# A change to a kernel

A Trainium2 kernel in Tile for eight cores. Each change is traced through the code before it is run; then its result is given, and at the end why.

## The inputs

From the reference program:

~~~python
kernel_name = 'mk_conv_seq_d1_conv_nhwc256_f00ea6'
~~~

The reference program's inputs, by name, type and shape, before any split over the cores:

~~~text
x: bfloat16 [16, 64, 64, 256]
L0_conv_qkv_w: bfloat16 [256, 768]
L0_conv_qkv_b: bfloat16 [768]
L0_conv_proj_w: bfloat16 [256, 256]
L0_conv_proj_b: bfloat16 [256]
L0_conv_n1_w: bfloat16 [256]
L0_conv_n1_b: bfloat16 [256]
L0_conv_n2_w: bfloat16 [256]
L0_conv_n2_b: bfloat16 [256]
L0_conv_mlp_w1: bfloat16 [256, 512]
L0_conv_mlp_b1: bfloat16 [512]
L0_conv_mlp_w2: bfloat16 [512, 256]
L0_conv_mlp_b2: bfloat16 [256]
~~~

## The kernel

This version passes the check below.

~~~python
import numpy as np
import concourse.bass as bass
import concourse.tile as tile
from concourse import mybir
from concourse.libnrt import ArmIdentity
from concourse.kernels.custom_comms.operand import get_peer_info
BF = mybir.dt.bfloat16
F32 = mybir.dt.float32
U16 = mybir.dt.uint16
ACT = mybir.ActivationFunctionType
ALU = mybir.AluOpType
POOL = mybir.EngineType.Pool
SP = mybir.EngineType.SP
NARM = 512
Q0 = [0, 9, 18, 27, 36, 45, 54]
QN = [9, 9, 9, 9, 9, 9, 10]
K0 = [0, 8, 17, 26, 35, 44, 53]
STYPE = [0, 1, 1, 1, 1, 1, 2]
SCALE = 32 ** -0.5
BIG = -30000.0
def input_shard_spec():
    return {"x": (("core_a", "core_b", "hbm"), None, None, None)}
def _rel(s, i):
    return min(max(i - 1, 0), 61) - K0[s]
def _mask_tables():
    left = np.zeros((128, 128), np.float32)
    for r in range(9):
        for a in range(11):
            for b in range(11):
                if not (r <= a <= r + 2):
                    left[r, a * 11 + b] = BIG
                if not (r <= b <= r + 2):
                    left[9 + r, a * 11 + b] = BIG
    offs = {}
    cols = []
    o = 0
    for ty, s in ((0, 0), (1, 1), (2, 6)):
        for blk in range(7):
            offs[(ty, blk)] = o
            for i in range(Q0[s], Q0[s] + QN[s]):
                for j in range(Q0[blk], Q0[blk] + QN[blk]):
                    v = np.zeros(32, np.float32)
                    v[_rel(s, i)] = 1.0
                    v[9 + _rel(blk, j)] = 1.0
                    cols.append(v)
                    o += 1
    right = np.stack(cols, axis=1)
    l4 = np.zeros((128, 128), np.float32)
    r4 = np.zeros((128, o), np.float32)
    for g in range(4):
        l4[32 * g:32 * g + 32] = left[:32]
        r4[32 * g:32 * g + 32] = right
    return l4, r4, offs, o
def kernel(tc, ins, outs):
    nc = tc.nc
    I = {k.replace("L0_conv_", ""): v for k, v in ins.items()}
    x2d = I["x"].rearrange("b h w c -> (b h w) c")
    out2d = outs[0].rearrange("b h w c -> (b h w) c")
    l4, r4, moffs, mtot = _mask_tables()
    l4_d = nc.inline_tensor(l4, name="mask_left")
    r4_d = nc.inline_tensor(r4, name="mask_right")
    eye_d = nc.inline_tensor(np.eye(128, dtype=np.float32), name="eye128")
    log2pa = {}
    for k in range(NARM):
        a = ArmIdentity(k, n=NARM)
        log2pa[(a.node_id_4, a.logical)] = a.pa
    from contextlib import ExitStack
    es = ExitStack()
    with es:
        sb = lambda name, bufs: es.enter_context(tc.sbuf_pool(name=name, bufs=bufs))
        es.enter_context(tc.manual_schedule(engines={mybir.EngineType.Activation, mybir.EngineType.PE}))
        cp = sb("const", 1)
        xp = sb("xp", 16)
        hp = sb("hp", 2)
        h2p = sb("h2p", 4)
        qkp = sb("qkp", 2)
        wp_ = sb("wp_", 2)
        vp = sb("vp", 2)
        pp = sb("pp", 2)
        rp = sb("rp", 2)
        tp = sb("tp", 2)
        up = sb("up", 3)
        gp = sb("gp", 4)
        op = sb("op", 2)
        sp = sb("sp", 2)
        psS = es.enter_context(tc.psum_pool(name="psS", bufs=1))
        psO = es.enter_context(tc.psum_pool(name="psO", bufs=1))
        psW = es.enter_context(tc.psum_pool(name="psW", bufs=3))
        xT = [[xp.tile([128, 2, 512], BF, name=f"xT{i}_{j}", tag="xT") for j in range(8)] for i in range(2)]
        def load(img):
            for j in range(8):
                nc.sync.dma_start_transpose(xT[img][j][:], x2d[img * 4096 + j * 512: img * 4096 + (j + 1) * 512, :])
        def const(shape, dt, name):
            return cp.tile(shape, dt, name=name)
        wqkv_raw = gp.tile([128, 2, 768], BF, name="wqkv_raw", tag="G")
        w1_raw = gp.tile([128, 2, 512], BF, name="w1_raw", tag="G")
        wqkv = const([128, 2, 768], BF, "wqkv")
        wp = const([128, 2, 256], BF, "wp")
        w1 = const([128, 2, 512], BF, "w1")
        w2 = const([128, 4, 256], BF, "w2")
        vecs = const([128, 18], BF, "vecs")
        vecf = const([128, 18], F32, "vecf")
        b1c = const([128, 4], BF, "b1c")
        b2b = const([128, 2, 256], BF, "b2b")
        ident = const([128, 128], BF, "ident")
        ml = const([128, 128], BF, "ml")
        mr = const([128, mtot], BF, "mr")
        ones = const([128, 32], BF, "ones")
        qkb = const([128, 2], F32, "qkb")
        pbe = const([128, 2], F32, "pbe")
        b1e = const([128, 4], F32, "b1e")
        vbb = const([128, 2], BF, "vbb")
        SET = "natural_log_exp_and_others"
        def load(img, js):
            for j in js:
                nc.sync.dma_start_transpose(xT[img][j][:], x2d[img * 4096 + j * 512: img * 4096 + (j + 1) * 512, :])
        load(0, range(2))
        nc.scalar.preload_act_table_set(SET)
        with nc.allow_non_contiguous_dma("small vectors"):
            vec = lambda nm, c, n, q: q.dma_start(vecs[:, c:c + n], I[nm].rearrange("(m p) -> p m", p=128))
            nc.scalar.dma_start(wqkv_raw[:], I["qkv_w"].rearrange("(k p) m -> p k m", p=128))
            vec("n1_w", 0, 2, nc.scalar)
            vec("n1_b", 2, 2, nc.scalar)
            vec("qkv_b", 8, 6, nc.scalar)
            load(0, range(2, 4))
            nc.gpsimd.dma_start(ml[:], l4_d[:])
            nc.gpsimd.dma_start(mr[:], r4_d[:])
            load(0, range(4, 8))
            vec("n2_w", 4, 2, nc.gpsimd)
            vec("n2_b", 6, 2, nc.gpsimd)
            vec("proj_b", 14, 2, nc.gpsimd)
            nc.gpsimd.dma_start(ident[:], eye_d[:])
            nc.sync.dma_start(wp[:], I["proj_w"].rearrange("(k p) m -> p k m", p=128))
            nc.sync.dma_start(w1_raw[:], I["mlp_w1"].rearrange("(k p) m -> p k m", p=128))
            nc.sync.dma_start(w2[:], I["mlp_w2"].rearrange("(k p) m -> p k m", p=128))
            nc.sync.dma_start(b1c[:], I["mlp_b1"].rearrange("(m p) -> p m", p=128))
            for t in range(2):
                nc.sync.dma_start(b2b[:, t, :], I["mlp_b2"][:].partition_broadcast(128))
        load(1, range(8))
        nc.vector.memset(ones[:], 1.0)
        def fold0():
            nc.vector.tensor_copy(vecf[:, 0:4], vecs[:, 0:4])
            nc.vector.tensor_copy(vecf[:, 8:14], vecs[:, 8:14])
            for k in range(2):
                nc.vector.tensor_scalar(wqkv[:, k, :], wqkv_raw[:, k, :], vecf[:, k:k + 1], None, op0=ALU.mult)
        def fold_bias(dst, w, m, src, add):
            pb = psW.tile([128, 512], F32, name="pw", tag="w")
            for k in range(2):
                nc.tensor.matmul(pb[:, 0:1], w[:, k, m * 128:(m + 1) * 128], src[k], start=(k == 0), stop=(k == 1))
            nc.vector.tensor_tensor(dst, pb[:, 0:1], add, op=ALU.add)
        def fold1():
            n1b = [vecs[:, 2 + k:3 + k] for k in range(2)]
            for m in range(2):
                fold_bias(qkb[:, m:m + 1], wqkv_raw, m, n1b, vecf[:, 8 + m:9 + m])
            for m in range(2):
                fold_bias(vbb[:, m:m + 1], wqkv_raw, 4 + m, n1b, vecf[:, 12 + m:13 + m])
        def fold2():
            nc.vector.tensor_copy(vecf[:, 4:8], vecs[:, 4:8])
            nc.vector.tensor_copy(vecf[:, 14:16], vecs[:, 14:16])
            for k in range(2):
                nc.vector.tensor_scalar(w1[:, k, :], w1_raw[:, k, :], vecf[:, 4 + k:5 + k], None, op0=ALU.mult)
            for m in range(2):
                fold_bias(pbe[:, m:m + 1], wp, m, [vbb[:, k:k + 1] for k in range(2)], vecf[:, 14 + m:15 + m])
            for m in range(4):
                fold_bias(b1e[:, m:m + 1], w1_raw, m, [vecs[:, 6 + k:7 + k] for k in range(2)], b1c[:, m:m + 1])
        class Asinh:
            def __init__(self, dst, src, before=None, eng=None):
                self.dst, self.src, self.before = dst, src, before
                self.eng = eng or nc.gpsimd
            def prep(self):
                if self.before:
                    self.before()
                self.u = up.tile([128, 2, 512], F32, name="u", tag="u")
                self.eng.tensor_tensor(self.u[:], self.src[:], self.src[:], op=ALU.mult)
            def ln(self):
                nc.scalar.activation(self.u[:], self.u[:], ACT.Ln, bias=1.0)
            def p1(self):
                self.ln()
                self.root()
            def root(self):
                u, x = self.u, self.src
                nc.scalar.activation(u[:], u[:], ACT.Exp, scale=0.5)
                sg = tp.tile([128, 2, 512], BF, name="sg", tag="sg")
                nc.vector.tensor_scalar(sg[:].bitcast(U16), x[:].bitcast(U16), 0x7FFF, None, op0=ALU.bitwise_and)
                nc.vector.tensor_tensor(u[:], sg[:], u[:], op=ALU.add)
            def p2(self):
                u, x = self.u, self.src
                sg = tp.tile([128, 2, 512], BF, name="sn", tag="sn", bufs=3)
                d = self.dst
                L = tp.tile([128, 2, 512], BF, name="L", tag="L")
                nc.scalar.activation(L[:], u[:], ACT.Ln)
                nc.vector.tensor_scalar(sg[:].bitcast(U16), x[:].bitcast(U16), 0x8000, 0x3F80, op0=ALU.bitwise_and, op1=ALU.bitwise_or)
                v = lambda t: t[:].rearrange("p k (r c) -> p k r c", c=64)
                self.eng.tensor_tensor(d, v(L), v(sg), op=ALU.mult)
        big = lambda nm: hp.tile([128, 64, 2, 64], BF, name=nm, tag="h")
        h1 = [big("h1")] * 2
        A = [big("A")] * 2
        H2 = {}
        G = {}
        def a1(img, j, eng=None):
            return Asinh(h1[img][:, 8 * j:8 * j + 8].rearrange("p r k c -> p k r c"), xT[img][j], eng=eng)
        def proj(img, j):
            for m in range(2):
                ps = psW.tile([128, 512], F32, name="pw", tag="w")
                for hh in range(2):
                    nc.tensor.matmul(ps[:].rearrange("p (r c) -> p r c", c=64), wp[:, hh, m * 128:(m + 1) * 128],
                                     A[img][:, 8 * j:8 * j + 8, hh, :], start=(hh == 0), stop=(hh == 1))
                xt = xT[img][j]
                nc.vector.scalar_tensor_tensor(xt[:, m, :], ps[:], pbe[:, m:m + 1], xt[:, m, :], op0=ALU.add, op1=ALU.add)
        def a2(img, j, eng=None):
            H2[img, j] = h = h2p.tile([128, 2, 512], BF, name=f"h2_{img}_{j}", tag="h2")
            return Asinh(h[:].rearrange("p k (r c) -> p k r c", c=64), xT[img][j], before=lambda: proj(img, j), eng=eng)
        def qkv(img, s):
            hv = h1[img]
            Kt = qkp.tile([128, 2, 7, 121], BF, name="Kt", tag="K")
            Qt = qkp.tile([128, 2, 640], BF, name="Qt", tag="Q")
            Vt = vp.tile([128, 7, 256], BF, name="Vt", tag="V")
            Wt = wp_.tile([128, 2, 7, 121], BF, name="Wt", tag="W")
            work = []
            def window(b):
                nc.gpsimd.tensor_copy(Wt[:, :, b, :].rearrange("p k (r c) -> p k r c", c=11),
                                      hv[:, K0[s]:K0[s] + 11, :, K0[b]:K0[b] + 11].rearrange("p r k c -> p k r c"))
            def kproj(hh, b0, nb):
                ps = psW.tile([128, 512], F32, name="pw", tag="w")
                for k in range(2):
                    nc.tensor.matmul(ps[:, :nb * 121], wqkv[:, k, (2 + hh) * 128:(3 + hh) * 128],
                                     Wt[:, k, b0:b0 + nb, :].rearrange("p b t -> p (b t)"), start=(k == 0), stop=(k == 1))
                nc.vector.tensor_copy(Kt[:, hh, b0:b0 + nb, :].rearrange("p b t -> p (b t)"), ps[:, :nb * 121])
            def qproj(hh, r0, nr):
                ps = psW.tile([128, 512], F32, name="pw", tag="w")
                for k in range(2):
                    nc.tensor.matmul(ps[:, :nr * 64].rearrange("p (r c) -> p r c", c=64), wqkv[:, k, hh * 128:(hh + 1) * 128],
                                     hv[:, Q0[s] + r0:Q0[s] + r0 + nr, k, :], start=(k == 0), stop=(k == 1))
                nc.vector.tensor_scalar(Qt[:, hh, r0 * 64:(r0 + nr) * 64], ps[:, :nr * 64], qkb[:, hh:hh + 1], None, op0=ALU.add)
            def vproj(b0, nb):
                ps = psW.tile([128, 512], F32, name="pw", tag="w")
                for b in range(nb):
                    for k in range(2):
                        nc.tensor.matmul(ps[:121, b * 256:(b + 1) * 256], Wt[:, k, b0 + b, :], wqkv[:, k, 512:768], start=(k == 0), stop=(k == 1))
                nc.vector.tensor_copy(Vt[:121, b0:b0 + nb, :], ps[:121, :nb * 256].rearrange("p (b c) -> p b c", b=nb))
            def w4():
                for b in range(7):
                    window(b)
            n2 = QN[s] - 5
            work = [w4,
                    lambda: (qproj(0, 0, 5), qproj(0, 5, n2)),
                    lambda: (qproj(1, 0, 5), qproj(1, 5, n2)),
                    lambda: (kproj(0, 0, 4), kproj(0, 4, 3)),
                    lambda: (vproj(0, 2), vproj(2, 2)),
                    lambda: (vproj(4, 2), vproj(6, 1)),
                    lambda: (kproj(1, 0, 4), kproj(1, 4, 3))]
            return (Qt, Kt, Vt), work
        class HG:
            def __init__(self, img, s, blocks, hhs, QKV):
                self.img, self.s, self.blocks, self.hhs = img, s, blocks, hhs
                self.Qt, self.Kt, self.Vt = QKV
                self.nr = QN[s]
                self.offs, o = {}, 0
                for b in blocks:
                    self.offs[b] = o
                    o += self.nr * QN[b]
                self.n = o
                self.m = o * len(hhs)
            def at(self, t, hh, g, lo, n):
                o = self.hhs.index(hh) * self.n + lo
                return t[:121, g, o:o + n]
            def scores(self):
                n, nr, offs = self.n, self.nr, self.offs
                mo = moffs[(STYPE[self.s], self.blocks[0])]
                Qv = self.Qt[:].rearrange("p h (r c) -> p h r c", c=64)
                self.S = S = psS.tile([128, 4, 512], F32, name="S", tag="S")
                for hh in self.hhs:
                    for g in range(4):
                        nc.tensor.matmul(self.at(S, hh, g, 0, n), ml[32 * g:32 * g + 18, :121], mr[32 * g:32 * g + 18, mo:mo + n],
                                         start=True, stop=False, tile_position=(32 * g, 0))
                    for b in self.blocks:
                        w = QN[b]
                        for g in range(4):
                            nc.tensor.matmul(self.at(S, hh, g, offs[b], nr * w),
                                             self.Kt[32 * g:32 * g + 32, hh, b, :],
                                             Qv[32 * g:32 * g + 32, hh, 0:nr, Q0[b]:Q0[b] + w],
                                             start=False, stop=(b == self.blocks[-1]), tile_position=(32 * g, 0))
            def exp(self):
                self.P = P = pp.tile([128, 4, 243], BF, name="P", tag="P")
                nc.scalar.activation(P[:121, :, :self.m], self.S[:121, :, :self.m], ACT.Exp, scale=SCALE)
            def pv(self):
                n, nr, offs, P = self.n, self.nr, self.offs, self.P
                self.O = O = psO.tile([128, 512], F32, name="O", tag="O")
                for e, hh in enumerate(self.hhs):
                    for g in range(4):
                        nc.tensor.matmul(O[32 * g:32 * g + 32, 256 + e * n:256 + e * n + n], ones[:121, :32], self.at(P, hh, g, 0, n),
                                         start=True, stop=True, tile_position=(0, 32 * g))
                for e, hh in enumerate(self.hhs):
                    for b in self.blocks:
                        w = QN[b]
                        for g in range(4):
                            nc.tensor.matmul(O[32 * g:32 * g + 32, e * n + offs[b]:e * n + offs[b] + nr * w],
                                             self.Vt[:121, b, hh * 128 + 32 * g:hh * 128 + 32 * g + 32],
                                             self.at(P, hh, g, offs[b], nr * w),
                                             start=True, stop=True, tile_position=(0, 32 * g))
            def norm_ln(self):
                n = self.n * len(self.hhs)
                self.r = rp.tile([128, 256], F32, name="r", tag="r")
                nc.scalar.activation(self.r[:, :n], self.O[:, 256:256 + n], ACT.Ln)
            def norm(self):
                self.norm_ln()
                self.norm_out()
            def norm_out(self):
                n, nr, s, O, r = self.n * len(self.hhs), self.nr, self.s, self.O, self.r
                nc.scalar.activation(r[:, :n], r[:, :n], ACT.Exp, scale=-1.0)
                rows = A[self.img][:, Q0[s]:Q0[s] + nr]
                b0, w = self.blocks[0], QN[self.blocks[0]]
                if len(self.hhs) == 2:
                    dst = rows[:, :, :, Q0[b0]:Q0[b0] + w].rearrange("p r h c -> p h r c")
                    src = lambda t: t[:, :n].rearrange("p (h r c) -> p h r c", h=2, c=w)
                else:
                    nb = len(self.blocks)
                    dst = rows[:, :, self.hhs[0], Q0[b0]:Q0[b0] + nb * w].rearrange("p r (b c) -> p b r c", c=w)
                    src = lambda t: t[:, :n].rearrange("p (b r c) -> p b r c", b=nb, c=w)
                nc.vector.tensor_tensor(dst, src(O), src(r), op=ALU.mult)
        def head_groups(img, s, QKV):
            step = 3 if QN[s] == 9 else 2
            out = [HG(img, s, list(range(b, b + step)), [hh], QKV) for hh in range(2) for b in range(0, 6, step)]
            return out + [HG(img, s, [6], [0, 1], QKV)]
        def mlp1(img, j):
            g = gp.tile([128, 4, 512], BF, name="G", tag="G")
            h2 = H2[img, j]
            for m in range(4):
                if m == 3:
                    ps = psO.tile([128, 512], F32, name="O", tag="O")
                else:
                    ps = psW.tile([128, 512], F32, name="pw", tag="w")
                for k in range(2):
                    nc.tensor.matmul(ps[:], w1[:, k, m * 128:(m + 1) * 128], h2[:, k, :], start=(k == 0), stop=(k == 1))
                nc.scalar.activation(g[:, m, :], ps[:], ACT.Gelu, bias=b1e[:, m:m + 1])
            G[img, j] = g
        def gelu_batch(img, js):
            nc.scalar.preload_act_table_set("gelu_and_others")
            for j in js:
                mlp1(img, j)
            nc.scalar.preload_act_table_set(SET)
        left = [16]
        opened = []
        OT = {}
        def open_send():
            st = sp.tile([128, 7, 1024], BF, name="st", tag="st")
            cm = tc.collective(replica_groups=[list(range(8))], shared_outs=[st[:]], sems=1, alternate_barrier_sems=True)
            opened.append((cm, cm.__enter__(), st))
        def mlp2(img, j, i):
            if i == 0:
                open_send()
                OT[img, j] = op.tile([128, 1024], BF, name="ot", tag="ot")
            ot = OT[img, j]
            g, xt = G[img, j], xT[img][j]
            ps = psW.tile([128, 512], F32, name="pw", tag="w")
            for t in range(2):
                tt = 2 * i + t
                for k in range(4):
                    nc.tensor.matmul(ps[:, t * 256:(t + 1) * 256], g[:, k, tt::4], w2[:, k, :], start=(k == 0), stop=False)
                for c in range(2):
                    nc.tensor.matmul(ps[:, t * 256 + c * 128:t * 256 + (c + 1) * 128],
                                     xt[:, c, tt::4], ident[:], start=False, stop=(c == 1))
            nc.vector.tensor_tensor(ot[:, i * 512:(i + 1) * 512], ps[:], b2b[:].rearrange("p t c -> p (t c)"), op=ALU.add)
            if i == 1:
                send(img, j * 512, ot)
        def send(img, tok, ot):
            dst = lambda q: out2d[(q * 2 + img) * 4096 + tok:(q * 2 + img) * 4096 + tok + 512, :].rearrange("(p t) c -> p (t c)", t=4)
            cm, cc, st = opened.pop()
            sem = cc.sems[0]
            for arm in tc.SwitchCoreId([POOL, SP], n=NARM):
                r = arm.logical % 8
                base = arm.logical - r
                root = log2pa[(arm.node_id_4, base)]
                if r != 0:
                    pi = get_peer_info(arm.pa, root)
                    cc.remote_dma(st[:, r - 1, :], ot[:], remote_sem=sem, pid=pi.peer_pid,
                                  routing_id=pi.peer_routing_id, dma_engine_mask=pi.peer_dma_mask)
                else:
                    tot = sum(bin(get_peer_info(log2pa[(arm.node_id_4, base + q)], arm.pa).peer_dma_mask).count("1") for q in range(1, 8))
                    cc.wait_entry_barrier(synchronizes=[st[:]])
                    cc.wait_inc(sem, tot, acquire=[st[:]])
                    nc.sync.dma_start(dst(0), ot[:])
                    for q in range(1, 8):
                        nc.sync.dma_start(dst(q), st[:, q - 1, :])
            cm.__exit__(None, None, None)
        au = [a1(0, j, nc.vector) for j in range(4)]
        au[0].prep()
        au[0].p1()
        au[1].prep()
        au[1].p1()
        au[0].p2()
        au[1].p2()
        fold0()
        fold1()
        nxt, work = qkv(0, 0)
        for w in work[:4]:
            w()
        au[2].prep()
        au[2].p1()
        au[3].prep()
        au[3].p1()
        cur = head_groups(0, 0, nxt)
        cur[0].scores()
        for w in work[4:]:
            w()
        au[2].p2()
        plan_a2 = {1 + j: [(0, j)] for j in range(6)}
        plan_a2[7] = [(0, 6), (0, 7)]
        for j in range(6):
            plan_a2[8 + j] = [(1, j)]
        gelu_after = {4: (0, range(0, 4)), 7: (0, range(4, 8)), 10: (1, range(0, 3)), 12: (1, range(3, 5))}
        pcs = []
        prev = None
        pend = au[3]
        ahead = a1(0, 4)
        ahead.prep()
        for g in range(14):
            img, s = divmod(g, 7)
            if g == 1:
                fold2()
            after, wq = [], []
            if g + 1 < 14:
                nxt, work = qkv(*divmod(g + 1, 7))
                work[0]()
                wq = work[1:]
                after = head_groups(*divmod(g + 1, 7), nxt)
            N = len(cur)
            pos = [0, 1, 2, 3, 4] if N == 5 else [0, 1, 3, 4, 6]
            fills = [[] for _ in range(N)]
            mine = [a2(i, j) for i, j in plan_a2.get(g, [])]
            u1, ahead = ahead, None
            if u1:
                fills[pos[0]] += [u1.ln, u1.root]
            if pend:
                fills[pos[1]].append(pend.p2)
            pend = None
            if len(mine) == 2:
                fills[pos[2]] += [mine[0].ln, mine[0].root]
                fills[pos[3]] += [u1.p2, mine[1].ln, mine[1].root]
                fills[pos[4]].append(mine[0].p2)
                pend = mine[1]
            else:
                if u1:
                    fills[pos[2]].append(u1.p2)
                if mine:
                    fills[pos[3]] += [mine[0].ln, mine[0].root]
                    pend = mine[0]
            wslots = [[] for _ in range(N)]
            for i, w in enumerate(wq):
                wslots[i * (N - 1) // len(wq)].append(w)
            quota = -(-len(pcs) // (min([b for b in gelu_after if b >= g], default=13) - g + 1))
            for i in range(N):
                hg = cur[i]
                hg.exp()
                if i + 1 < N:
                    cur[i + 1].scores()
                elif after:
                    after[0].scores()
                if prev:
                    prev.norm_ln()
                if i == pos[2] and len(mine) == 2:
                    mine[1].prep()
                if prev and fills[i]:
                    fills[i].pop(0)()
                if prev:
                    prev.norm_out()
                for f in fills[i]:
                    f()
                for w in wslots[i][:1]:
                    w()
                hg.pv()
                prev = hg
                for w in wslots[i][1:]:
                    w()
                if i == pos[0] and mine:
                    mine[0].prep()
                if pcs and quota > 0 and (i > 0 or quota >= N):
                    mlp2(*pcs.pop(0))
                    quota -= 1
                if i == N - 1 and g < 11:
                    ahead = a1((g + 5) // 8, (g + 5) % 8)
                    ahead.prep()
            cur = after
            if g in gelu_after or g == 13:
                prev.norm()
                prev = None
            if g in gelu_after:
                if pend:
                    pend.p2()
                pend = None
                im, js = gelu_after[g]
                gelu_batch(im, js)
                pcs += [(im, j, i) for j in js for i in range(2)]
        tail = [a2(1, 6, nc.vector), a2(1, 7, nc.vector)]
        tail[0].prep()
        pend.p2()
        tail[0].ln()
        tail[1].prep()
        tail[0].root()
        tail[1].ln()
        while pcs:
            mlp2(*pcs.pop(0))
        tail[1].root()
        tail[0].p2()
        tail[1].p2()
        nc.scalar.preload_act_table_set("gelu_and_others")
        mlp1(1, 5)
        mlp1(1, 6)
        mlp2(1, 5, 0)
        mlp2(1, 5, 1)
        mlp1(1, 7)
        for j in (6, 7):
            for i in range(2):
                mlp2(1, j, i)
~~~

## The check

Each version is built for the chip and then run in the instruction-level simulator with its race detector on. The run must end, and the outputs must be finite and agree with the reference within bounds. A version can fail by a data race, a semaphore race, a deadlock, NaN or inf, wrong values, a read of memory that it has not written, or a refusal by the build. The simulator fills memory that was never written with NaN and refuses most reads of bytes that still belong to an earlier tile. Tile gives a tile its slot at its first write; tiles of one tag take their slots in the order in which the code first writes them, while other ready work may be reordered; a deadlock over slots is found when the kernel is built.

## Change 1, to the kernel above

~~~diff
--- before.py
+++ after.py
@@ -71,16 +71,17 @@
         es.enter_context(tc.manual_schedule(engines={mybir.EngineType.Activation, mybir.EngineType.PE}))
         cp = sb("const", 1)
         xp = sb("xp", 16)
-        hp = sb("hp", 2)
+        hp = sb("hp", 1)
+        h1p = sb("h1p", 3)
         h2p = sb("h2p", 4)
         qkp = sb("qkp", 2)
-        wp_ = sb("wp_", 2)
         vp = sb("vp", 2)
+        dp = es.enter_context(tc.tile_pool(name="dp", bufs=1, space=bass.MemoryType.DRAM))
         pp = sb("pp", 2)
         rp = sb("rp", 2)
         tp = sb("tp", 2)
         up = sb("up", 3)
-        gp = sb("gp", 4)
+        gp = sb("gp", 3)
         op = sb("op", 2)
         sp = sb("sp", 2)
         psS = es.enter_context(tc.psum_pool(name="psS", bufs=1))
@@ -192,13 +193,16 @@
                 nc.vector.tensor_scalar(sg[:].bitcast(U16), x[:].bitcast(U16), 0x8000, 0x3F80, op0=ALU.bitwise_and, op1=ALU.bitwise_or)
                 v = lambda t: t[:].rearrange("p k (r c) -> p k r c", c=64)
                 self.eng.tensor_tensor(d, v(L), v(sg), op=ALU.mult)
-        big = lambda nm: hp.tile([128, 64, 2, 64], BF, name=nm, tag="h")
-        h1 = [big("h1")] * 2
+        big = lambda nm: hp.tile([128, 64, 2, 64], BF, name=nm)
+        Qi, Ki = big("Qi"), big("Ki")
+        H1 = {}
+        Vd = [dp.tile([4096, 256], BF, name=f"Vd{i}") for i in range(2)]
         A = [big("A")] * 2
         H2 = {}
         G = {}
         def a1(img, j, eng=None):
-            return Asinh(h1[img][:, 8 * j:8 * j + 8].rearrange("p r k c -> p k r c"), xT[img][j], eng=eng)
+            H1[img, j] = h = h1p.tile([128, 2, 512], BF, name="h1", tag="h1")
+            return Asinh(h[:].rearrange("p k (r c) -> p k r c", c=64), xT[img][j], eng=eng)
         def proj(img, j):
             for m in range(2):
                 ps = psW.tile([128, 512], F32, name="pw", tag="w")
@@ -210,50 +214,44 @@
         def a2(img, j, eng=None):
             H2[img, j] = h = h2p.tile([128, 2, 512], BF, name=f"h2_{img}_{j}", tag="h2")
             return Asinh(h[:].rearrange("p k (r c) -> p k r c", c=64), xT[img][j], before=lambda: proj(img, j), eng=eng)
-        def qkv(img, s):
-            hv = h1[img]
-            Kt = qkp.tile([128, 2, 7, 121], BF, name="Kt", tag="K")
-            Qt = qkp.tile([128, 2, 640], BF, name="Qt", tag="Q")
-            Vt = vp.tile([128, 7, 256], BF, name="Vt", tag="V")
-            Wt = wp_.tile([128, 2, 7, 121], BF, name="Wt", tag="W")
-            work = []
-            def window(b):
-                nc.gpsimd.tensor_copy(Wt[:, :, b, :].rearrange("p k (r c) -> p k r c", c=11),
-                                      hv[:, K0[s]:K0[s] + 11, :, K0[b]:K0[b] + 11].rearrange("p r k c -> p k r c"))
-            def kproj(hh, b0, nb):
+        def qkv(img, j):
+            h = H1[img, j]
+            Vst = vp.tile([128, 4, 256], BF, name="Vst", tag="Vst")
+            def vproj(i):
+                ps = psW.tile([128, 512], F32, name="pw", tag="w")
+                for t in range(2):
+                    for k in range(2):
+                        nc.tensor.matmul(ps[:, t * 256:(t + 1) * 256], h[:, k, (2 * i + t) * 128:(2 * i + t + 1) * 128],
+                                         wqkv[:, k, 512:768], start=(k == 0), stop=(k == 1))
+                nc.vector.tensor_copy(Vst[:, 2 * i:2 * i + 2, :], ps[:].rearrange("p (t c) -> p t c", t=2))
+                if i == 1:
+                    nc.sync.dma_start(Vd[img][j * 512:(j + 1) * 512, :].rearrange("(t p) c -> p t c", p=128), Vst[:])
+            def proj_to(dst, m, bias):
                 ps = psW.tile([128, 512], F32, name="pw", tag="w")
                 for k in range(2):
-                    nc.tensor.matmul(ps[:, :nb * 121], wqkv[:, k, (2 + hh) * 128:(3 + hh) * 128],
-                                     Wt[:, k, b0:b0 + nb, :].rearrange("p b t -> p (b t)"), start=(k == 0), stop=(k == 1))
-                nc.vector.tensor_copy(Kt[:, hh, b0:b0 + nb, :].rearrange("p b t -> p (b t)"), ps[:, :nb * 121])
-            def qproj(hh, r0, nr):
-                ps = psW.tile([128, 512], F32, name="pw", tag="w")
-                for k in range(2):
-                    nc.tensor.matmul(ps[:, :nr * 64].rearrange("p (r c) -> p r c", c=64), wqkv[:, k, hh * 128:(hh + 1) * 128],
-                                     hv[:, Q0[s] + r0:Q0[s] + r0 + nr, k, :], start=(k == 0), stop=(k == 1))
-                nc.vector.tensor_scalar(Qt[:, hh, r0 * 64:(r0 + nr) * 64], ps[:, :nr * 64], qkb[:, hh:hh + 1], None, op0=ALU.add)
-            def vproj(b0, nb):
-                ps = psW.tile([128, 512], F32, name="pw", tag="w")
-                for b in range(nb):
-                    for k in range(2):
-                        nc.tensor.matmul(ps[:121, b * 256:(b + 1) * 256], Wt[:, k, b0 + b, :], wqkv[:, k, 512:768], start=(k == 0), stop=(k == 1))
-                nc.vector.tensor_copy(Vt[:121, b0:b0 + nb, :], ps[:121, :nb * 256].rearrange("p (b c) -> p b c", b=nb))
-            def w4():
-                for b in range(7):
-                    window(b)
-            n2 = QN[s] - 5
-            work = [w4,
-                    lambda: (qproj(0, 0, 5), qproj(0, 5, n2)),
-                    lambda: (qproj(1, 0, 5), qproj(1, 5, n2)),
-                    lambda: (kproj(0, 0, 4), kproj(0, 4, 3)),
-                    lambda: (vproj(0, 2), vproj(2, 2)),
-                    lambda: (vproj(4, 2), vproj(6, 1)),
-                    lambda: (kproj(1, 0, 4), kproj(1, 4, 3))]
-            return (Qt, Kt, Vt), work
+                    nc.tensor.matmul(ps[:], wqkv[:, k, m * 128:(m + 1) * 128], h[:, k, :], start=(k == 0), stop=(k == 1))
+                d = dst[:, 8 * j:8 * j + 8, m % 2, :]
+                p = ps[:].rearrange("p (r c) -> p r c", c=64)
+                if bias:
+                    nc.vector.tensor_scalar(d, p, qkb[:, m:m + 1], None, op0=ALU.add)
+                else:
+                    nc.vector.tensor_copy(d, p)
+            return [lambda: vproj(0), lambda: vproj(1), lambda: proj_to(Ki, 2, False), lambda: proj_to(Ki, 3, False),
+                    lambda: proj_to(Qi, 0, True), lambda: proj_to(Qi, 1, True)]
+        def windows(img, s):
+            Kt = qkp.tile([128, 2, 7, 121], BF, name="Kt", tag="K")
+            Vt = vp.tile([128, 7, 256], BF, name="Vt", tag="V")
+            vd = Vd[img][:].rearrange("(r c) d -> r c d", c=64)
+            for b in range(7):
+                nc.sync.dma_start(Vt[:121, b, :], vd[K0[s]:K0[s] + 11, K0[b]:K0[b] + 11, :])
+            for b in range(7):
+                nc.gpsimd.tensor_copy(Kt[:, :, b, :].rearrange("p k (r c) -> p k r c", c=11),
+                                      Ki[:, K0[s]:K0[s] + 11, :, K0[b]:K0[b] + 11].rearrange("p r k c -> p k r c"))
+            return head_groups(img, s, (Kt, Vt))
         class HG:
             def __init__(self, img, s, blocks, hhs, QKV):
                 self.img, self.s, self.blocks, self.hhs = img, s, blocks, hhs
-                self.Qt, self.Kt, self.Vt = QKV
+                self.Kt, self.Vt = QKV
                 self.nr = QN[s]
                 self.offs, o = {}, 0
                 for b in blocks:
@@ -267,7 +265,6 @@
             def scores(self):
                 n, nr, offs = self.n, self.nr, self.offs
                 mo = moffs[(STYPE[self.s], self.blocks[0])]
-                Qv = self.Qt[:].rearrange("p h (r c) -> p h r c", c=64)
                 self.S = S = psS.tile([128, 4, 512], F32, name="S", tag="S")
                 for hh in self.hhs:
                     for g in range(4):
@@ -278,7 +275,7 @@
                         for g in range(4):
                             nc.tensor.matmul(self.at(S, hh, g, offs[b], nr * w),
                                              self.Kt[32 * g:32 * g + 32, hh, b, :],
-                                             Qv[32 * g:32 * g + 32, hh, 0:nr, Q0[b]:Q0[b] + w],
+                                             Qi[32 * g:32 * g + 32, Q0[self.s]:Q0[self.s] + nr, hh, Q0[b]:Q0[b] + w],
                                              start=False, stop=(b == self.blocks[-1]), tile_position=(32 * g, 0))
             def exp(self):
                 self.P = P = pp.tile([128, 4, 243], BF, name="P", tag="P")
@@ -334,9 +331,9 @@
                     nc.tensor.matmul(ps[:], w1[:, k, m * 128:(m + 1) * 128], h2[:, k, :], start=(k == 0), stop=(k == 1))
                 nc.scalar.activation(g[:, m, :], ps[:], ACT.Gelu, bias=b1e[:, m:m + 1])
             G[img, j] = g
-        def gelu_batch(img, js):
+        def gelu_batch(chunks):
             nc.scalar.preload_act_table_set("gelu_and_others")
-            for j in js:
+            for img, j in chunks:
                 mlp1(img, j)
             nc.scalar.preload_act_table_set(SET)
         left = [16]
@@ -392,23 +389,28 @@
         au[1].p2()
         fold0()
         fold1()
-        nxt, work = qkv(0, 0)
-        for w in work[:4]:
+        w0, w1_ = qkv(0, 0), qkv(0, 1)
+        for w in w0[:2] + w1_[:2] + w0[2:] + w1_[2:4]:
+            w()
+        cur = windows(0, 0)
+        for w in w1_[4:]:
             w()
         au[2].prep()
-        au[2].p1()
+        au[2].ln()
+        au[2].root()
         au[3].prep()
-        au[3].p1()
-        cur = head_groups(0, 0, nxt)
         cur[0].scores()
-        for w in work[4:]:
+        au[2].p2()
+        au[3].ln()
+        au[3].root()
+        for w in qkv(0, 2):
             w()
-        au[2].p2()
         plan_a2 = {1 + j: [(0, j)] for j in range(6)}
         plan_a2[7] = [(0, 6), (0, 7)]
         for j in range(6):
             plan_a2[8 + j] = [(1, j)]
-        gelu_after = {4: (0, range(0, 4)), 7: (0, range(4, 8)), 10: (1, range(0, 3)), 12: (1, range(3, 5))}
+        gelu_after = {3: [(0, 0), (0, 1), (0, 2)], 6: [(0, 3), (0, 4), (0, 5)], 8: [(0, 6), (0, 7), (1, 0)],
+                      11: [(1, 1), (1, 2), (1, 3)], 13: [(1, 4), (1, 5)]}
         pcs = []
         prev = None
         pend = au[3]
@@ -419,11 +421,9 @@
             if g == 1:
                 fold2()
             after, wq = [], []
-            if g + 1 < 14:
-                nxt, work = qkv(*divmod(g + 1, 7))
-                work[0]()
-                wq = work[1:]
-                after = head_groups(*divmod(g + 1, 7), nxt)
+            c = g + 3
+            if c < 16:
+                wq = qkv(c // 8, c % 8)
             N = len(cur)
             pos = [0, 1, 2, 3, 4] if N == 5 else [0, 1, 3, 4, 6]
             fills = [[] for _ in range(N)]
@@ -447,11 +447,13 @@
                     pend = mine[0]
             wslots = [[] for _ in range(N)]
             for i, w in enumerate(wq):
-                wslots[i * (N - 1) // len(wq)].append(w)
+                wslots[min(i // 2, N - 1) if g < 13 else 0].append(w)
             quota = -(-len(pcs) // (min([b for b in gelu_after if b >= g], default=13) - g + 1))
             for i in range(N):
                 hg = cur[i]
                 hg.exp()
+                if i == N - 2 and g < 13:
+                    after = windows(*divmod(g + 1, 7))
                 if i + 1 < N:
                     cur[i + 1].scores()
                 elif after:
@@ -488,26 +490,21 @@
                 if pend:
                     pend.p2()
                 pend = None
-                im, js = gelu_after[g]
-                gelu_batch(im, js)
-                pcs += [(im, j, i) for j in js for i in range(2)]
+                gelu_batch(gelu_after[g])
+                pcs += [(im, j, i) for im, j in gelu_after[g] for i in range(2)]
         tail = [a2(1, 6, nc.vector), a2(1, 7, nc.vector)]
         tail[0].prep()
-        pend.p2()
+        tail[1].prep()
         tail[0].ln()
-        tail[1].prep()
+        tail[1].ln()
         tail[0].root()
-        tail[1].ln()
+        tail[1].root()
         while pcs:
             mlp2(*pcs.pop(0))
-        tail[1].root()
         tail[0].p2()
         tail[1].p2()
         nc.scalar.preload_act_table_set("gelu_and_others")
-        mlp1(1, 5)
         mlp1(1, 6)
-        mlp2(1, 5, 0)
-        mlp2(1, 5, 1)
         mlp1(1, 7)
         for j in (6, 7):
             for i in range(2):
~~~

### Trace

1. The hunks in the diff's order.
 - Pools: `hp` goes to bufs 1, `h1p` (3) and DRAM pool `dp` (1) are new, `wp_` goes, `gp` goes from 4 to 3.
 - Images: `big` loses its tag; `Qi`, `Ki` and `A` are [128,64,2,64]; `h1` becomes per-chunk tiles `H1[img, j]`; `Vd` is two DRAM tiles [4096,256].
 - `a1` makes an `h1` tile per chunk.
 - `qkv` now projects one 512-token chunk to `Vst` → `Vd`, `Ki` and `Qi`. `windows` builds `Kt` and `Vt` per strip.
 - `HG`: `Qt` goes, and the scores matmul reads `Qi`.
 - `gelu_batch` takes (img, j) pairs.
 - The prologue is reordered and `gelu_after` has new keys.
 - Main loop: `wq = qkv(c // 8, c % 8)` with `c = g + 3`, slots `min(i // 2, N - 1)`, `windows` at `i == N - 2`.
 - The tail loses `pend.p2()` and chunk (1,5).

2. Space. `const` uses one-buffer pool `cp` with distinct names and no tags, so names separate slots, and `hp` holds three 16384-byte tiles. Bytes per partition: const 13696, xT 32768, hp 49152, h1p 6144, h2p 8192, K 6784, V 7168, Vst 4096, pp 3888, rp 2048, tp 14336, up 12288, gp 12288, op 4096, sp 28672. The sum is 205616. The Trainium skill gives about 208 KiB usable, which is 212992. It fits with about 7 KiB to spare.

3. Slots of `gp`. `wqkv_raw` and `w1_raw` take two; the first batch after g=3 needs three. `fold1` and `fold2` are the raw tiles' last readers, both issued by g=1, so their slots are free. After g=3 `pcs` holds 6: quotas at g=4, 5, 6 are 6/3, 4/2, 2/1, all 2, so it empties before the batch at 6. Then 3 and 3 at g=7, 8; 2, 2, 2 at g=9 to 11; 3 and 3 at g=12, 13. With N=5 and `i > 0`, four places cover a quota of 3. The last batch is two tiles, drained by `while pcs` before `mlp1(1, 6)`. No slot cycle here.

4. `h2` before each gelu batch. `plan_a2` gives (0,0) to (0,2) in g=1 to 3, and `if pend: pend.p2()` flushes the last one before `gelu_batch`. At g=8, (0,6), (0,7) and (1,0) are done likewise; at g=13, (1,5) is flushed. This also covers the removed `pend.p2()` of the tail, where `pend` is now None.

5. Does the image-1 write to `Qi` and `Ki` destroy rows image 0 still needs? Chunk (1,j) is projected at g = 5 + j. At g=5 it writes rows 0-7 while strip 5 reads query rows 45-53 and `windows(0, 6)` reads rows 53-63. At g=6 it writes rows 8-15 against query rows 54-63. No overlap.

6. Are `Ki` and `Vd` complete at each `windows`? For image 0, `windows(0, 0)` needs rows 0-10, chunks 0 and 1; the prologue issues `w0[:2]`, `w1_[:2]`, `w0[2:]` and `w1_[2:4]` first. `windows(0, 1)` at g=0 needs rows 8-18, chunk 2 at most. For image 1, `windows(1, s)` runs at g = 6 + s, with chunks to 1 + s issued: s=0 needs row 10 of 15, s=3 needs row 36 of 39, s=6 needs row 63 of 63. Within one g the six works lie in slots 0, 0, 1, 1, 2, 2, and `windows` runs at i = 3 (N=5) or i = 5 (N=7). Ordering holds by program order; `Vd` writes and reads are both accesses of a DRAM tile.

7. The `Vt` load. Source [11,11,256], destination `Vt[:121, b, :]`, both 30976 elements. The destination steps partitions in dim 0 only, so the Trainium skill's warning about a later dim that steps partitions does not apply to it as written. Whether the builder accepts unequal ranks is not printed; no verdict rests on it.

8. Who writes each `H1` tile before `qkv` reads it? The only writer is `self.eng.tensor_tensor(d, v(L), v(sg), op=ALU.mult)` in `p2`. Chunks 0 and 1: `au[0].p2()` and `au[1].p2()` precede `qkv(0, 0)` and `qkv(0, 1)`. Chunk 2: `au[2].p2()` precedes the `qkv(0, 2)` loop. Chunk 3: the prologue has `au[3].prep()`, `au[3].ln()` and `au[3].root()`, but no `au[3].p2()`; it is left to `pend = au[3]`.

9. Trip g=0 by hand. `c = 3`, so `wq = qkv(0, 3)` and `h = H1[0, 3]`, the tile of `au[3]`. Strip 0 has QN 9, so N = 5 and `pos = [0, 1, 2, 3, 4]`. `fills[0]` is `[u1.ln, u1.root]`, where `u1` is chunk 4. `fills[pos[1]].append(pend.p2)` puts the write of chunk 3 at i = 1. `wslots[0]` is `[vproj(0), vproj(1)]`.
 At i = 0 the order is `hg.exp()`, `cur[1].scores()`, then `prev` is None so nothing pops, then `u1.ln`, `u1.root`, then `for w in wslots[i][:1]: w()`, which is `vproj(0)`. Its matmul takes `h[:, k, ...]` as operand. After `hg.pv()`, `vproj(1)` reads the remaining half. Only at i = 1 does `pend.p2` write that tile for the first time.

10. Could another write of the same name rescue it? `H1[0, 3]` is assigned once, in `au = [a1(0, j, nc.vector) for j in range(4)]`; `prep` and `root` write `u` and `sg`, not `dst`. In the old code strip 0 read only window rows 0-10 and query rows 0-8, so chunk 3 could wait until g=0. That slack is gone, and it was consumed by the chunk schedule. Dependencies follow the code's order, so the later write becomes a write-after-read, never a producer of the matmul.

11. Is it only the first trip? At g=1, c = 4: `u1` of g=0 was chunk 4, whose `p2` was at `pos[2]` of g=0, so it is written in time. At g=5, c = 8 is (1,0): it was prepared at the end of g=3 by `a1(8 // 8, 8 % 8)` and written in g=4. At g=12, c = 15 was written in g=11. Only chunk 3 is early.

12. Weighing. Space, G slots, h2, row overlap and window coverage close. The tile has no slot at that read, as a slot comes with the first write, so the read meets memory that is unwritten or another tile's. It could also surface as a build-time slot cycle or as NaN, but the direct form is a read of unwritten memory. The forecast is a failure by such a read.

Verdict before the run: it reads memory that it has not written, or goes out of bounds (chance of passing: 4 in 100).

### Result

The version read memory that it had not written, or went out of bounds.

~~~text
concourse.bass_interp.WorkerFailure: Worker process crashed during simulation: 1 (exit code 1), 2 (exit code 1), 3 (exit code 1), 4 (exit code 1), 5 (exit code 1), 6 (exit code 1), 7 (exit code 1), 8 (exit code 1)
Worker 1 raised RuntimeError: Attempt to read data for sbuf tensor h1_225 (id: 46) accessed memory that's potentially conflicting with
- h1_222 (line 204, id: 43)
(The other workers' errors are in this exception's `raised`, and on stderr.)
~~~

## Trying a fix

Steps 8 and 9 found it. `h1_225` (id 46), fourth of ids 43 to 46, is chunk (0,3); `h1_222` is chunk (0,0), whose slot it inherits under `h1p` bufs 3. The repair must issue `au[3].p2()` before `qkv(0, 3)` is used, and only once.

~~~diff
--- before.py
+++ after.py
@@ -404,4 +404,5 @@
         au[3].ln()
         au[3].root()
+        au[3].p2()
         for w in qkv(0, 2):
             w()
@@ -414,5 +415,5 @@
         pcs = []
         prev = None
-        pend = au[3]
+        pend = None
         ahead = a1(0, 4)
         ahead.prep()
~~~

Chunk (0,3) is now written before trip 0 reads it, and `pend = None` prevents a second write. Its slot is that of chunk (0,0), whose last reads are issued earlier in `w0`. Later chunks are written in trip c - 4 and read in trip c - 3, so three slots suffice. No space is added. The remaining risk is a fault hidden behind the first read, chiefly in the `Vd` round trip or the sends. Chance of passing: 80 in 100.

The patched version passed the check.

The pass confirms the cause: with chunk (0,3) written in the prologue the refused read is gone, and no second fault showed in the `Vd` round trip or the sends under this check; the patched version was not run on a chip. The patch cures the fault. It gives up the deferral of that `p2` into strip 0. Calling `pend.p2` in trip 0 ahead of `wslots[0]` would also mend it. The two hunks were run only together.

## Why change 1 failed

The rule, from the check: a version may not read memory that it has not written, and the simulator also refuses most reads of bytes that still belong to an earlier tile. So, save for a read that the simulator does not refuse, a tile's first write must come before its first read, whether or not its slot held an earlier tile.

Before the change, `h1` was one whole-image tile, and chunk 3's rows 24-31 were first needed by strip 2's window (rows 17-27), at g = 1, after the deferred `p2` of g = 0.

By the code a chip would be harmed: the manual PE order would project V of chunk (0,3) from chunk 0's leftover bytes (not run).

The trace in hindsight. Step 9 decided it, with steps 8 and 10. Step 11 rightly limited the fault to chunk 3. The real cause was reached.

Step 2 is false in one term: "pp 3888". It rounds other tiles up to 32 bytes (`Kt` 3388 to 3392), so 1944 becomes 1952, giving 3904 and a total of 205632. The room is unchanged in effect.

The result settles step 12's alternatives: the build gave a program and the simulator refused a read, so no slot cycle or NaN came first. The doubt of step 7 over ranks is settled by the patched version, which keeps that load and passed.

To carry over. When a whole-image buffer becomes one tile per chunk and its consumer moves earlier, place each chunk's deferred write against its first read within the first loop trip, slot by slot, including writes carried over from the prologue.
